# A change to a kernel

A Trainium2 kernel in raw Bass. Each change is traced through the code before it is run; then its result is given, and at the end why.

## The inputs

From the reference program:

~~~python
kernel_name = 'mk_dlrm_tower_d1_rec_r8_75e179'
~~~

The reference program's inputs, by name, type and shape:

~~~text
dense_ctx: float32 [2048, 16]
ids: int32 [2048, 40]
tbl_0: float32 [12500, 32]
tbl_1: float32 [125000, 32]
tbl_2: float32 [1000, 32]
tbl_3: float32 [1000, 32]
tbl_4: float32 [1250, 32]
tbl_5: float32 [1250, 32]
tbl_6: float32 [125000, 32]
tbl_7: float32 [1250, 32]
tbl_8: float32 [1250, 32]
tbl_9: float32 [1250, 32]
tbl_10: float32 [1250, 32]
tbl_11: float32 [12500, 32]
tbl_12: float32 [1000, 32]
tbl_13: float32 [1250, 32]
tbl_14: float32 [125000, 32]
tbl_15: float32 [1250, 32]
tbl_16: float32 [1250, 32]
tbl_17: float32 [1000, 32]
tbl_18: float32 [1250, 32]
tbl_19: float32 [1000, 32]
tbl_20: float32 [12500, 32]
tbl_21: float32 [12500, 32]
tbl_22: float32 [125000, 32]
tbl_23: float32 [12500, 32]
tbl_24: float32 [1000, 32]
tbl_25: float32 [1250, 32]
tbl_26: float32 [1250, 32]
tbl_27: float32 [125000, 32]
tbl_28: float32 [125000, 32]
tbl_29: float32 [12500, 32]
tbl_30: float32 [125000, 32]
tbl_31: float32 [1250, 32]
tbl_32: float32 [1000, 32]
tbl_33: float32 [1000, 32]
tbl_34: float32 [1000, 32]
tbl_35: float32 [1000, 32]
tbl_36: float32 [1000, 32]
tbl_37: float32 [1000, 32]
tbl_38: float32 [1000, 32]
tbl_39: float32 [1000, 32]
W_top1: float32 [32, 512]
b_top1: float32 [512]
W_top2: float32 [512, 256]
b_top2: float32 [256]
W_top3: float32 [256, 1]
L0_rec_W: float32 [780, 32, 32]
L0_rec_dense_w: float32 [780, 16]
L0_rec_dense_b: float32 [16]
L0_rec_gamma: float32 [16]
L0_rec_beta: float32 [16]
~~~

## The kernel

This version passes the check below. Parts that the changes do not touch are left out, as marked.

~~~python
import concourse.bass as bass
import concourse.mybir as mybir
from concourse.alu_op_type import AluOpType as ALU
from contextlib import ExitStack
F32 = mybir.dt.float32
F32R = mybir.dt.float32r
I32 = mybir.dt.int32
BF16 = mybir.dt.bfloat16
FP16 = mybir.dt.float16
ACT = mybir.ActivationFunctionType
AX = mybir.AxisListType
FIELDS, EMB, DENSE, BATCH = 40, 32, 16, 2048
LN_EPS = 1e-3
SLOTS = 4
GROUPS = FIELDS // SLOTS
CB = 256
BT = CB // 128
CHUNKS = BATCH // CB
GATHERS = SLOTS * BT
HID1, HID2 = 512, 256
M1, M2 = HID1 // 128, HID2 // 128
TILE = SLOTS * EMB
DIAG_B = 9 * EMB
PICK_STEPS = 2
PICKS = PICK_STEPS * SLOTS
PICK_ROWS = 1000
PICK_P = 125
PICK_V = PICK_ROWS // PICK_P
PARTS = 3
TILES = BATCH // 128
WSTAGE = 850
STAGE = 4 * WSTAGE
# ... lines 33 to 36 left out
    for step in range(GROUPS):
# ... lines 38 to 42 left out
BATCHES = batches_of_chunk()
NB = len(BATCHES)
W_WIDTH = {"full": SLOTS * TILE, "diag": 2 * (TILE + DIAG_B)}
W_START = [sum(W_WIDTH[b[0]] for b in BATCHES[:n]) for n in range(NB + 1)]
W_COLS = W_START[-1]
PIECES = W_COLS // STAGE
assert PIECES * STAGE == W_COLS and NB == 50
DIAG_WINDOW = {1: 0, 2: 2, 3: 5}
DIAG_SOURCE = {1: 3, 2: 1, 3: 2}
def first_batch(step):
    return min([n for n, b in enumerate(BATCHES) if b[3] == step], default=None)
def last_batch(step):
# ... lines 55 to 91 stand in the diff
    return min(PIECES, -(-W_START[b + 1] // STAGE) + 1)
def tower(nc, ids, pick_ids, iota, scratch, dense_ctx, tables, w_pairs, dense_w, dense_b, gamma, beta, eye, group_sum,
          w1, b1, w2, b2, w3, out):
    order = position_order()
    ctx = ExitStack()
    with ctx:
        def sb(name, shape, dt=F32):
            return ctx.enter_context(nc.sbuf_tensor(name, shape, dt))
        def sem(name):
            return ctx.enter_context(nc.semaphore(name))
        w_stack = sb("w_stack", [128, W_COLS], F32R)
# ... lines 103 to 105 left out
        dw = sb("dw", [128, NB * SLOTS, DENSE])
        index = sb("index", [128, (GROUPS - PICK_STEPS) * GATHERS], I32)
        x_rows = sb("x_rows", [128, GROUPS, BT, TILE])
        x_halves = sb("x_halves", [128, 2, BT * SLOTS, 2, 2, EMB])
        x_stack = sb("x_stack", [128, 2, SLOTS, CB], F32R)
        x_cols = sb("x_cols", [128, 2 * GROUPS, CB])
        u = sb("u", [128, U_RING, SLOTS, CB])
        ident = sb("ident", [128, 128])
        gsum = sb("gsum", [128, DENSE])
        ones = sb("ones", [1, 128])
        db_row = sb("db_row", [1, DENSE])
        gamma_b = sb("gamma_b", [128, DENSE])
        beta_b = sb("beta_b", [128, DENSE])
        w1_sb = sb("w1_sb", [2 * DENSE, HID1])
        w2_sb = sb("w2_sb", [128, M1, HID2])
        w3_sb = sb("w3_sb", [128, M2])
# ... lines 122 to 127 stand in the diff
        ln_sq = sb("ln_sq", [128, BT, DENSE])
        ln_var = sb("ln_var", [128, BT])
        ln_ve = sb("ln_ve", [128, BT])
        ln_root = sb("ln_root", [128, BT])
        ln_rstd = sb("ln_rstd", [128, BT])
        ln_z = sb("ln_z", [128, BT, DENSE])
        ln_g = sb("ln_g", [128, BT, DENSE])
        z_rows = sb("z_rows", [128, BT, 2 * DENSE])
        z_cols = sb("z_cols", [2 * DENSE, CB])
        hid = w_raw[:, :, :].rearrange("p a n -> p (a n)")
# ... lines 138 to 145 stand in the diff
        parts = pool_cols[:, 0:n_parts // 2].bitcast(BF16).rearrange("p (t v s e) -> p t v s e", t=PICKS, v=PICK_V, s=PARTS)
        pick_table = pool_cols[:, n_parts // 2:n_parts // 2 + PICKS * PICK_V * EMB].rearrange(
            "p (t v e) -> p t v e", t=PICKS, v=PICK_V)
        one_hot = [u[0:PICK_P, i, :, :].rearrange("p a n -> p (a n)").bitcast(BF16) for i in range(U_RING)]
        halves_flat = x_halves[:, :, :, :, :, :].rearrange("p s g a h e -> p (s g a h e)")
        pick_ids_sb = halves_flat[0:PICKS, 0:BATCH].bitcast(I32)
        wide_ids = [halves_flat[:, i * BATCH // 2:(i + 1) * BATCH // 2].bitcast(FP16) for i in range(2)]
# ... lines 153 to 167 stand in the diff
        w_in = sem("w_in")
        dw_in, ident_in, mlp_in = sem("dw_in"), sem("ident_in"), sem("mlp_in")
        gather_turn = sem("gather_turn")
# ... lines 171 to 177 stand in the diff
        x_hi, x_lo, x_dup = sem("x_hi"), sem("x_lo"), sem("x_dup")
        cols_tp, stack_tp = sem("cols_tp"), sem("stack_tp")
        cols_ok, stack_ok = sem("cols_ok"), sem("stack_ok")
        t_ok, u_ok, summed = sem("t_ok"), sem("u_ok"), sem("summed")
        h_out = sem("h_out")
# ... lines 183 to 194 stand in the diff
        def _(pool):
            def gather(c, step):
                if step == PICK_STEPS:
                    pool.wait_ge(index_hi, 16 * (c + 1))
# ... lines 199 to 205 stand in the diff
                    for bt in range(BT):
                        n = (step - PICK_STEPS) * GATHERS + r * BT + bt
                        pool.indirect_dma_start(
                            x_rows[:, step, bt, r * EMB:(r + 1) * EMB], None, table,
                            bass.IndirectOffsetOnAxis(ap=index[:, n:n + 1], axis=0),
                        ).then_inc(gathered[step], 16)
# ... lines 212 to 217 left out
        def _(sp):
            half = (INDEX_SPLIT - PICK_STEPS) * GATHERS
            def load_indices(c, lo):
                if not isinstance(c, int) or c > 0:
                    for step in range(INDEX_SPLIT, GROUPS) if lo else range(PICK_STEPS, INDEX_SPLIT):
                        sp.wait_ge(gathered[step], rows_in(c - 1, step))
                src = ids[bass.ds(c, 1)].rearrange("a p n -> p (a n)")
                sp.dma_start(index[:, lo * half:(lo + 1) * half],
                             src[:, lo * half:(lo + 1) * half]).then_inc(index_lo if lo else index_hi, 16)
            def load_piece(n):
                sp.dma_start(w_raw[:, n % 2, :], w_pairs[n]).then_inc(staged[n % 2], 16)
            def copy_piece(n):
                sp.wait_ge(w_lo, n + 1)
                if n == PIECES - 1:
                    sp.wait_ge(wide_ok, 4 * PICKS)
                for quarter in range(4):
                    at = n * STAGE + quarter * WSTAGE
                    for part in range(4):
                        half_of = w_high if part < 2 else w_low
                        sp.dma_start(w_stack[part * EMB:(part + 1) * EMB, at:at + WSTAGE].bitcast(F32),
                                     half_of[quarter * EMB:(quarter + 1) * EMB, :].bitcast(F32)).then_inc(w_in, 16)
                if n + 2 < PIECES:
# ... lines 240 to 246 stand in the diff
            sp.dma_start(pick_ids_sb, pick_ids).then_inc(pick_ids_in, 16)
            sp.dma_start(ident[:, :], eye).then_inc(ident_in, 16)
            for t in range(PICKS):
                sp.dma_start(pick_table[:, t], tables[pick_field(t)].rearrange("(p v) e -> p v e", v=PICK_V))\
                  .then_inc(tables_in, 16)
                if t == 0:
                    sp.dma_start(iota_sb[:, :], iota).then_inc(iota_in, 16)
# ... lines 254 to 261 stand in the diff
                                 picked[:, t % 2, chunk * BT:(chunk + 1) * BT, :]).then_inc(stored[t % 2], 16)
                if t in PIECE_AFTER:
                    copy_piece(PIECE_AFTER[t])
            for i in range(2):
# ... lines 266 to 278 stand in the diff
                for step in range(PICK_STEPS):
                    load_picked(c, step)
        @block.scalar
        def _(act):
            def split_piece(n):
# ... lines 284 to 286 left out
                nc.scalar.activation(w_high[:, :], w_raw[:, n % 2, :], ACT.Copy).then_inc(w_hi, 1)
            def widen_ids(t):
                if t >= 2:
                    act.wait_ge(hot, PICK_V * (t - 1))
                for k in range(4):
                    act.wait_ge(wide_mm, 4 * t + k + 1)
                    nc.scalar.activation(wide_ids[t % 2][:, k * 512:(k + 1) * 512],
                                         wide_ps[:, (k % 2) * 512:(k % 2 + 1) * 512], ACT.Copy).then_inc(wide_ok, 1)
            def split_table(t):
                act.wait_ge(tables_in, 16 * PICKS)
# ... lines 297 to 331 stand in the diff
                   .then_inc(dense_in, 16)
            def norm_root(c):
# ... lines 334 to 355 stand in the diff
                for b in range(NB):
                    if before is None:
                        while pieces < pieces_before(b):
                            split_piece(pieces)
                            pieces += 1
                    elif b == HSUM_AT:
                        sums_out(before)
                        load_dense(before)
                    if before is not None and b == ROOT_AT:
# ... lines 365 to 391 stand in the diff
            nc.scalar.activation(select_r, ident[0:PICKS, 0:PICKS].unsqueeze(2).to_broadcast([PICKS, PICKS, 128]),
                                 ACT.Copy).then_inc(ids_ok, 1)
            act.wait_ge(ids_ok, 2)
# ... lines 395 to 408 stand in the diff
            with act.Fori(1, CHUNKS - 1) as c:
                chunk(c, c % 2, c - 1, c + 1)
# ... lines 411 to 419 stand in the diff
            def split_piece(n):
                dve.wait_ge(w_hi, n + 1)
                nc.vector.tensor_tensor(w_low[:, :], w_raw[:, n % 2, :], w_high[:, :], ALU.subtract).then_inc(w_lo, 1)
            def split_table(t):
                dve.wait_ge(part_h, t + 1)
                nc.vector.tensor_tensor(part_rest[:, t % 2], pick_table[:, t], parts[:, t, :, 0, :],
                                        ALU.subtract).then_inc(part_hr, 1)
            def low_part(t):
                dve.wait_ge(part_m, t + 1)
                nc.vector.tensor_tensor(parts[:, t, :, 2, :], part_rest[:, t % 2], parts[:, t, :, 1, :],
                                        ALU.subtract).then_inc(part_l, 1)
            def one_hots(t, v):
                n = t * PICK_V + v
                if n >= U_RING:
                    dve.wait_ge(hot_used, n - U_RING + 1)
# ... lines 435 to 449 stand in the diff
            def multiply(c, b, parity):
                kind, q, k, step = BATCHES[b]
# ... lines 452 to 483 stand in the diff
                    op = nc.vector.tensor_reduce(ln_var[:, :], ln_sq[:, :, :], AX.X, ALU.add)
                elif n == 5:
                    op = nc.vector.tensor_scalar(ln_ve[:, :], ln_var[:, :], 1.0 / DENSE, LN_EPS, ALU.mult, ALU.add)
# ... lines 487 to 496 left out
            def chunk(c, parity, before, after):
                pieces = FIRST_PIECES
                for b in range(NB):
                    if before is None:
                        while pieces < pieces_before(b):
                            split_piece(pieces)
                            pieces += 1
# ... lines 504 to 515 stand in the diff
            low_part(0)
            for t in range(PICKS):
                dve.wait_ge(wide_ok, 4 * (t + 1))
                for v in range(PICK_V):
# ... lines 520 to 536 stand in the diff
            for n in range(LN_OPS):
# ... lines 538 to 677 stand in the diff
def pair_layout():
    out = []
    for b, (kind, q, k, _) in enumerate(BATCHES):
# ... lines 681 to 685 left out
        else:
            for g in range(2):
# ... lines 688 to 690 left out
                for s in (1, 2, 3):
                    at = w + TILE + (DIAG_WINDOW[s] + s) * EMB
# ... lines 693 to 695 left out
def kernel(**inputs):
# ... lines 697 to 705 left out
    dense_w = np.zeros((SLOTS, NB * SLOTS, DENSE), np.float32)
    for col, tile, slot, i, j in pair_layout():
# ... lines 708 to 711 left out
        dense_w[slot, tile] = dense_in[pair]
# ... lines 713 to 716 left out
    data = {
# ... lines 718 to 728 left out
        "group_sum": np.tile(np.eye(32, DENSE, dtype=np.float32), (SLOTS, 1)),
# ... lines 730 to 747 left out
~~~

## The check

Each version is built for the chip and then run in the instruction-level simulator with its race detector on. The run must end, and the outputs must be finite and agree with the reference within bounds. A version can fail by a data race, a semaphore race, a deadlock, NaN or inf, wrong values, a read of memory that it has not written, or a refusal by the build. The simulator fills memory that was never written with NaN and refuses most reads of bytes that still belong to an earlier tile.

## Change 1, to the kernel above

~~~diff
--- before.py
+++ after.py
@@ -55,37 +55,41 @@
     if step % 2 == 0:
         return first_batch(step + 1)
     return max(n for n, b in enumerate(BATCHES) if b[3] == step)
-U_RING = 3
-def u_previous(b):
-    slot = b % U_RING
+T_RING = 3
+U_RING = 4
+def slot_age(b, ring):
     n = b - 1
-    while (n % NB) % U_RING != slot:
+    while (n % NB) % ring != b % ring:
         n -= 1
     return b - n
-def places():
-    prep, tp = {}, {}
-    for step in range(2, GROUPS + 2):
-        own = [n for n, b in enumerate(BATCHES) if b[3] == min(step - 1, GROUPS - 1)]
-        a = own[0] + len(own) // 2 - 1
-        if step == GROUPS:
-            a = own[0] + 1
-        if step == GROUPS + 1:
-            a = own[-1] - 3
-        prep.setdefault(a, []).append(step)
-        tp.setdefault(own[-1] if step == GROUPS + 1 else min(a + 2, own[-1]), []).append(step)
-    return prep, tp
-PREP_AT, TP_AT = places()
+PREP = {2: (None, None, None, 0, 1), 3: (0, 0, 1, 2, 3), 4: (1, 2, 4, 5, 6), 5: (4, 5, 7, 8, 9),
+        6: (8, 10, 12, 13, 14), 7: (13, 15, 16, 18, 19), 8: (20, 22, 23, 25, 26), 9: (27, 29, 30, 32, 33),
+        10: (35, 37, 38, 41, 42), 11: (39, 40, 43, 49, 49), 12: (44, 45, 46, None, None)}
+HI, LO, COLS, STACK0, STACK1 = range(5)
+MLP_KINDS = [("rows", 0)] + [("turn", 0)] + [("layer1", m) for m in range(M1)] \
+    + [("layer2", m) for m in range(2 * M2)] + [("layer3", 0)]
+MLP_STEPS = len(MLP_KINDS)
+MLP_AT = dict(zip((10, 27, 29, 31, 34, 35, 36, 37, 39, 40, 43), range(MLP_STEPS)))
+HSUM_AT = 3
+LN_OPS = 10
+ROOT_OP = 5
+LN_AT = {12 + n + (2 if n > ROOT_OP else 0): n for n in range(LN_OPS)}
+ROOT_AT = 12 + ROOT_OP + 1
 INDEX_SPLIT = (PICK_STEPS + GROUPS) // 2
-HSUM_AT = 1
 PIECE_AFTER = {1: 0, 3: 1, 5: 2, 7: 3}
 FIRST_PIECES = len(PIECE_AFTER)
-MLP_STEPS = 2 + M1 + M2 + 1
-MLP_AT = {3: 0, 18: 1, **{20 + 2 * m: 2 + m for m in range(M1 + M2 + 1)}}
-LN_OPS = 10
-ROOT_OP = 5
-LN_AT = {5 + n + (2 if n > ROOT_OP else 0): n for n in range(LN_OPS)}
-ROOT_AT = 5 + ROOT_OP + 1
-assert max(MLP_AT) < NB - 2
+assert len(MLP_AT) == MLP_STEPS and max(LN_AT) < 27
+def steps_at(b, what):
+    return [step for step, at in sorted(PREP.items()) if at[what] == b]
+def side_uses(with_mlp, with_next):
+    out = []
+    for b in range(NB):
+        if with_mlp and b in MLP_AT:
+            out.append(("mlp", MLP_AT[b]))
+        out += [("stack", step, half) for half in (0, 1) for step in steps_at(b, STACK0 + half)
+                if step < GROUPS or with_next]
+        out += [("cols", step) for step in steps_at(b, COLS) if step < GROUPS or with_next]
+    return out
 def pick_field(t):
     return position_order()[SLOTS * (GROUPS - 1 - t // SLOTS) + t % SLOTS]
 def pieces_before(b):
@@ -122,6 +126,7 @@
         b1_sb = sb("b1_sb", [128, M1])
         b2_sb = sb("b2_sb", [128, M2])
         h_sums = sb("h_sums", [128, CB])
+        h_rows = sb("h_rows", [128, BT, DENSE])
         ln_sum = sb("ln_sum", [128, BT])
         ln_mean = sb("ln_mean", [128, BT])
         ln_cent = sb("ln_cent", [128, BT, DENSE])
@@ -138,8 +143,9 @@
         hid1 = hid[:, 0:M1 * CB].rearrange("p (m n) -> p m n", m=M1)
         hid2 = hid[:, M1 * CB:(M1 + M2) * CB].rearrange("p (m n) -> p m n", m=M2)
         y_row = sb("y_row", [1, CB])
-        picked = sb("picked", [128, 2, TILES, EMB])
-        part_rest = sb("part_rest", [PICK_P, 2, PICK_V, EMB])
+        picked = w2_sb[:, :, :].rearrange("p a n -> p (a n)").rearrange("p (i t e) -> p i t e", i=2, t=TILES)
+        part_rest = x_rows[0:PICK_P, 0:PICK_STEPS, :, :].rearrange("p i b n -> p i (b n)").rearrange(
+            "p i (v e) -> p i v e", v=PICK_V)
         iota_sb = sb("iota_sb", [128, PICK_V])
         pool_cols = x_cols[0:PICK_P, :, :].rearrange("p a n -> p (a n)")
         n_parts = PICKS * PICK_V * PARTS * EMB
@@ -153,15 +159,12 @@
         ids_r = w_stack[0:PICKS, W_COLS - BATCH:W_COLS]
         select_r = w_stack[0:PICKS, W_COLS - BATCH - PICKS * 128:W_COLS - BATCH].rearrange("k (t m) -> k t m", t=PICKS)
         assert BATCH + PICKS * 128 <= STAGE
-        t_ps = ctx.enter_context(nc.psum_tensor("t_ps", [128, 2, SLOTS, CB], F32))
-        stack_ps = ctx.enter_context(nc.psum_tensor("stack_ps", [128, SLOTS, CB], F32))
-        mlp_bank = ctx.enter_context(nc.psum_tensor("mlp_bank", [128, 512], F32))
+        t_ps = ctx.enter_context(nc.psum_tensor("t_ps", [128, T_RING, SLOTS, CB], F32))
+        side_ps = ctx.enter_context(nc.psum_tensor("side_ps", [128, 512], F32))
         h_ps = ctx.enter_context(nc.psum_tensor("h_ps", [128, 512], F32))
-        cols_ps = stack_ps[:, 0, :]
-        mlp_ps = mlp_bank[:, 0:CB]
-        picks_ps = t_ps[:, :, :, :].rearrange("p a r n -> p (a r n)").rearrange("p (k n) -> p k n", k=4)
+        picks_ps = t_ps[:, 0:2, :, :].rearrange("p a r n -> p (a r n)").rearrange("p (k n) -> p k n", k=4)
         picks_ps = picks_ps[:, :, 0:4 * PARTS * EMB].rearrange("p k (t s e) -> p k t s e", t=4, s=PARTS)
-        wide_ps = stack_ps[:, :, :].rearrange("p r n -> p (r n)")
+        wide_ps = t_ps[:, 2, :, :].rearrange("p r n -> p (r n)")
         index_hi, index_lo = sem("index_hi"), sem("index_lo")
         gathered = [sem(f"gathered{s}") for s in range(GROUPS)]
         staged = [sem(f"staged{i}") for i in range(2)]
@@ -171,7 +174,7 @@
         pick_ids_in, tables_in, iota_in = sem("pick_ids_in"), sem("tables_in"), sem("iota_in")
         ids_ok, wide_mm, wide_ok = sem("ids_ok"), sem("wide_mm"), sem("wide_ok")
         part_h, part_hr, part_m, part_l = sem("part_h"), sem("part_hr"), sem("part_m"), sem("part_l")
-        hot, hot_used, pick_sum = sem("hot"), sem("hot_used"), sem("pick_sum")
+        hot, hot_used, pick_high, pick_add, pick_sum = sem("hot"), sem("hot_used"), sem("pick_high"), sem("pick_add"), sem("pick_sum")
         stored = [sem(f"stored{i}") for i in range(2)]
         dense_in, y_out = sem("dense_in"), sem("y_out")
         w_hi, w_lo = sem("w_hi"), sem("w_lo")
@@ -183,12 +186,20 @@
         memset_ok = sem("memset_ok")
         mlp_mm, mlp_act, ln_op, root = sem("mlp_mm"), sem("mlp_act"), sem("ln_op"), sem("root")
         block = ctx.enter_context(nc.Block())
+        small = [(gsum[:, :], group_sum), (db_row[:, :], dense_b), (gamma_b[:, :], gamma.to_broadcast([128, DENSE])),
+                 (beta_b[:, :], beta.to_broadcast([128, DENSE])), (w1_sb[:, :], w1),
+                 (w2_sb[:, :, :], w2.rearrange("(k p) n -> p k n", p=128)),
+                 (w3_sb[:, :], w3), (b1_sb[:, :], b1), (b2_sb[:, :], b2)]
         def batch_no(c, b):
             return c * NB + b + 1
         def group_no(c, step):
             return c * GROUPS + step + 1
+        def stack_no(c, step, half):
+            return 2 * (c * GROUPS + step) + half + 1
         def mlp_no(c, n):
             return c * MLP_STEPS + n + 1
+        def first(c):
+            return isinstance(c, int) and c == 0
         def rows_in(c, step):
             return 16 * (c + 1) * (1 if step < PICK_STEPS else GATHERS)
         @block.gpsimd
@@ -199,7 +210,7 @@
                 if step == INDEX_SPLIT:
                     pool.wait_ge(index_lo, 16 * (c + 1))
                 if not isinstance(c, int):
-                    pool.wait_ge(stack_tp, group_no(c - 1, step))
+                    pool.wait_ge(stack_tp, stack_no(c - 1, step, 1))
                     pool.sem_inc(gather_turn, 1)
                 for r in range(SLOTS):
                     table = tables[order[SLOTS * (GROUPS - 1 - step) + r]]
@@ -240,7 +251,7 @@
                     load_piece(n + 2)
             def load_picked(c, step):
                 if not isinstance(c, int) or c > 0:
-                    sp.wait_ge(stack_tp, group_no(c - 1, step))
+                    sp.wait_ge(stack_tp, stack_no(c - 1, step, 1))
                 src = scratch[bass.ds(c, 1), step].rearrange("a p n -> p (a n)")
                 sp.dma_start(x_rows[:, step, :, :].rearrange("p b n -> p (b n)"), src).then_inc(gathered[step], 16)
             load_indices(0, 0)
@@ -254,8 +265,11 @@
             load_indices(0, 1)
             load_piece(0)
             load_piece(1)
+            for s in range(SLOTS):
+                sp.dma_start(dw[s * EMB:(s + 1) * EMB, :, :],
+                             dense_w[s:s + 1].to_broadcast([EMB, NB * SLOTS, DENSE])).then_inc(dw_in, 16)
             for t in range(PICKS):
-                sp.wait_ge(pick_sum, t + 1)
+                sp.wait_ge(pick_sum, 2 * (t + 1))
                 for chunk in range(CHUNKS):
                     dst = scratch[chunk, t // SLOTS].rearrange("p (b n) -> p b n", b=BT)
                     sp.dma_start(dst[:, :, (t % SLOTS) * EMB:(t % SLOTS + 1) * EMB],
@@ -266,13 +280,15 @@
                 sp.wait_ge(stored[i], 16 * CHUNKS * PICKS // 2)
             for step in range(PICK_STEPS):
                 load_picked(0, step)
-            for n in range(FIRST_PIECES, PIECES):
+            load_indices(1, 0)
+            copy_piece(FIRST_PIECES)
+            for step in range(PICK_STEPS):
+                load_picked(1, step)
+            load_indices(1, 1)
+            for n in range(FIRST_PIECES + 1, PIECES):
                 copy_piece(n)
-            for c in range(1, 2):
-                load_indices(c, 0)
-                load_indices(c, 1)
-                for step in range(PICK_STEPS):
-                    load_picked(c, step)
+            for dst, src in small:
+                sp.dma_start(dst, src).then_inc(mlp_in, 16)
             with sp.Fori(2, CHUNKS) as c:
                 load_indices(c, 0)
                 load_indices(c, 1)
@@ -297,35 +313,43 @@
                 nc.scalar.activation(parts[:, t, :, 0, :], pick_table[:, t], ACT.Copy).then_inc(part_h, 1)
                 act.wait_ge(part_hr, t + 1)
                 nc.scalar.activation(parts[:, t, :, 1, :], part_rest[:, t % 2], ACT.Copy).then_inc(part_m, 1)
-            def halves(c, step, parity):
+            def high_picked(t):
+                act.wait_ge(hot_used, PICK_V * (t + 1))
+                if t >= 2:
+                    act.wait_ge(stored[t % 2], 16 * CHUNKS * (t // 2))
+                own = picked[:, t % 2].rearrange("p (k t) e -> p k t e", k=4)
+                for i in range(2):
+                    ks = slice(2 * i, 2 * i + 2)
+                    nc.scalar.activation(own[:, ks], picks_ps[:, ks, :, 0, :], ACT.Copy).then_inc(pick_high, 1)
+            def high_half(c, step):
                 own = x_halves[:, step % 2]
-                q_rows = x_rows[:, step, :, :].rearrange("p b (s e) -> p (b s) e", e=EMB)
-                act.wait_ge(gathered[step], rows_in(c, step))
-                if not isinstance(c, int) or c * GROUPS + step >= 2:
-                    act.wait_ge(stack_tp, group_no(c, step) - 2)
+                rows = x_rows[:, step % GROUPS, :, :].rearrange("p b (s e) -> p (b s) e", e=EMB)
+                act.wait_ge(gathered[step % GROUPS], rows_in(c + step // GROUPS, step % GROUPS))
+                if not first(c) or step >= 2:
+                    act.wait_ge(stack_tp, stack_no(c, step - 2, 1))
                 nc.scalar.activation(own[:, :, :, 0, :].bitcast(F32R),
-                                     q_rows.unsqueeze(2).to_broadcast([128, BT * SLOTS, 2, EMB]),
+                                     rows.unsqueeze(2).to_broadcast([128, BT * SLOTS, 2, EMB]),
                                      ACT.Copy).then_inc(x_hi, 1)
-                act.wait_ge(cols_tp, group_no(c, step))
-                nc.scalar.activation(
-                    x_cols[:, bass.ds(parity * GROUPS + GROUPS - 1 - step, 1), :].rearrange("p a n -> p (a n)"),
-                    cols_ps, ACT.Copy).then_inc(cols_ok, 1)
+            def low_again(c, step):
+                own = x_halves[:, step % 2]
                 act.wait_ge(x_lo, group_no(c, step))
                 nc.scalar.activation(own[:, :, 1, 1, :].bitcast(F32R), own[:, :, 0, 1, :].bitcast(F32R),
                                      ACT.Copy).then_inc(x_dup, 1)
-            def stack(c, step):
-                act.wait_ge(stack_tp, group_no(c, step))
-                if step >= 2:
-                    act.wait_ge(t_ok, batch_no(c, last_batch(step - 2)))
-                elif not isinstance(c, int) or c > 0:
-                    act.wait_ge(t_ok, batch_no(c - 1, last_batch(GROUPS - 2 + step)))
-                nc.scalar.activation(x_stack[:, step % 2], stack_ps[:, :, :], ACT.Copy).then_inc(stack_ok, 1)
+            def cols_out(c, step, parity):
+                block_no = (parity if step < GROUPS else 1 - parity) * GROUPS + GROUPS - 1 - step % GROUPS
+                act.wait_ge(cols_tp, group_no(c, step))
+                nc.scalar.activation(x_cols[:, bass.ds(block_no, 1), :].rearrange("p a n -> p (a n)"),
+                                     side_ps[:, 0:CB], ACT.Copy).then_inc(cols_ok, 1)
+            def stack_out(c, step, half):
+                act.wait_ge(stack_tp, stack_no(c, step, half))
+                if half == 0:
+                    if step in (GROUPS, GROUPS + 1) or 2 <= step < GROUPS:
+                        act.wait_ge(t_ok, batch_no(c, last_batch(step - 2)))
+                nc.scalar.activation(x_stack[:, step % 2, 2 * half:2 * half + 2, :],
+                                     side_ps[:, :].rearrange("p (r n) -> p r n", r=2), ACT.Copy).then_inc(stack_ok, 1)
             def sums_out(c):
                 act.wait_ge(summed, batch_no(c, NB - 1))
-                for g in range(SLOTS):
-                    last = nc.scalar.activation(h_sums[32 * g:32 * g + DENSE, :],
-                                                h_ps[32 * g:32 * g + DENSE, 0:CB], ACT.Copy)
-                    last.then_inc(h_out, 1)
+                nc.scalar.activation(h_sums[:, :], h_ps[:, 0:CB], ACT.Copy).then_inc(h_out, 1)
             def load_dense(c):
                 act.dma_start(z_rows[:, :, DENSE:2 * DENSE],
                               dense_ctx[bass.ds(c, 1)].rearrange("a (b p) n -> p (a b) n", p=128))\
@@ -334,22 +358,24 @@
                 act.wait_ge(ln_op, c * LN_OPS + ROOT_OP + 1)
                 nc.scalar.activation(ln_root[:, :], ln_ve[:, :], ACT.Sqrt).then_inc(root, 1)
             def mlp_step(c, n):
-                if n == 0:
-                    return
+                kind, m = MLP_KINDS[n]
                 act.wait_ge(mlp_mm, mlp_no(c, n))
-                if n == 1:
-                    nc.scalar.activation(z_cols[:, :], mlp_ps[0:2 * DENSE, :], ACT.Copy).then_inc(mlp_act, 1)
-                elif n < 2 + M1:
-                    m = n - 2
-                    nc.scalar.activation(hid1[:, m, :], mlp_ps, ACT.Relu, bias=b1_sb[:, m:m + 1])\
-                      .then_inc(mlp_act, 1)
-                elif n < 2 + M1 + M2:
-                    m = n - 2 - M1
-                    nc.scalar.activation(hid2[:, m, :], mlp_ps, ACT.Relu, bias=b2_sb[:, m:m + 1])\
-                      .then_inc(mlp_act, 1)
+                if kind == "rows":
+                    op = nc.scalar.activation(h_rows[:, :, :], side_ps[:, 0:BT * DENSE]
+                                              .rearrange("p (b d) -> p b d", d=DENSE), ACT.Copy)
+                elif kind == "turn":
+                    op = nc.scalar.activation(z_cols[:, :], side_ps[0:2 * DENSE, 0:CB], ACT.Copy)
+                elif kind == "layer1":
+                    op = nc.scalar.activation(hid1[:, m, :], side_ps[:, 0:CB], ACT.Relu, bias=b1_sb[:, m:m + 1])
+                elif kind == "layer2":
+                    at = m % 2 * 128
+                    op = nc.scalar.activation(hid2[:, m // 2, at:at + 128], side_ps[:, 0:128], ACT.Relu,
+                                              bias=b2_sb[:, m // 2:m // 2 + 1])
                 else:
-                    nc.scalar.activation(y_row[:, :], mlp_ps[0:1, :], ACT.Copy).then_inc(mlp_act, 1)
-                    act.wait_ge(mlp_act, (MLP_STEPS - 1) * (c + 1))
+                    op = nc.scalar.activation(y_row[:, :], side_ps[0:1, 0:CB], ACT.Copy)
+                op.then_inc(mlp_act, 1)
+                if kind == "layer3":
+                    act.wait_ge(mlp_act, mlp_no(c, n))
                     act.dma_start(out[bass.ds(c, 1), :], y_row[:, :]).then_inc(y_out, 16)
             def chunk(c, parity, before, after):
                 pieces = FIRST_PIECES
@@ -365,27 +391,19 @@
                         norm_root(before)
                     if before is not None and b in MLP_AT:
                         mlp_step(before, MLP_AT[b])
-                    for step in PREP_AT.get(b, []):
-                        if step < GROUPS:
-                            halves(c, step, parity)
-                        elif after is not None:
-                            halves(after, step - GROUPS, 1 - parity)
-                    for step in TP_AT.get(b, []):
-                        if step < GROUPS:
-                            stack(c, step)
-                        elif after is not None:
-                            stack(after, step - GROUPS)
+                    for half in (0, 1):
+                        for step in steps_at(b, STACK0 + half):
+                            if step < GROUPS or after is not None:
+                                stack_out(c, step, half)
+                    for step in steps_at(b, HI):
+                        if step < GROUPS or after is not None:
+                            high_half(c, step)
+                    for step in steps_at(b, COLS):
+                        if step < GROUPS or after is not None:
+                            cols_out(c, step, parity)
+                            low_again(c, step)
                 if before is not None:
                     act.wait_ge(y_out, 16 * (before + 1))
-            small = [(gsum[:, :], group_sum), (db_row[:, :], dense_b), (gamma_b[:, :], gamma.to_broadcast([128, DENSE])),
-                     (beta_b[:, :], beta.to_broadcast([128, DENSE])), (w1_sb[:, :], w1),
-                     (w2_sb[:, :, :], w2.rearrange("(k p) n -> p k n", p=128)),
-                     (w3_sb[:, :], w3), (b1_sb[:, :], b1), (b2_sb[:, :], b2)]
-            for s in range(SLOTS):
-                act.dma_start(dw[s * EMB:(s + 1) * EMB, :, :],
-                              dense_w[s:s + 1].to_broadcast([EMB, NB * SLOTS, DENSE])).then_inc(dw_in, 16)
-            for dst, src in small:
-                act.dma_start(dst, src).then_inc(mlp_in, 16)
             act.wait_ge(pick_ids_in, 16)
             nc.scalar.activation(ids_r, pick_ids_sb, ACT.Copy).then_inc(ids_ok, 1)
             act.wait_ge(ident_in, 16)
@@ -395,14 +413,23 @@
             split_table(0)
             widen_ids(0)
             for t in range(PICKS):
+                if t >= 1:
+                    high_picked(t - 1)
                 if t + 1 < PICKS:
                     split_table(t + 1)
                     widen_ids(t + 1)
                 if t in PIECE_AFTER:
                     split_piece(PIECE_AFTER[t])
+            high_picked(PICKS - 1)
             for step in range(2):
-                halves(0, step, 0)
-                stack(0, step)
+                high_half(0, step)
+                cols_out(0, step, 0)
+                low_again(0, step)
+                for half in (0, 1):
+                    stack_out(0, step, half)
+            high_half(0, 2)
+            cols_out(0, 2, 0)
+            low_again(0, 2)
             chunk(0, 0, None, 1)
             act.wait_ge(mlp_in, 16 * len(small))
             act.wait_ge(memset_ok, 2)
@@ -411,9 +438,10 @@
             chunk(CHUNKS - 1, (CHUNKS - 1) % 2, CHUNKS - 2, None)
             sums_out(CHUNKS - 1)
             load_dense(CHUNKS - 1)
-            norm_root(CHUNKS - 1)
             for n in range(MLP_STEPS):
                 mlp_step(CHUNKS - 1, n)
+                if n == 0:
+                    norm_root(CHUNKS - 1)
             act.wait_ge(y_out, 16 * CHUNKS)
         @block.vector
         def _(dve):
@@ -435,15 +463,20 @@
                 nc.vector.tensor_scalar(one_hot[n % U_RING], wide_ids[t % 2][0:PICK_P, :],
                                         iota_sb[0:PICK_P, v:v + 1], None, ALU.is_equal).then_inc(hot, 1)
             def sum_parts(t):
-                dve.wait_ge(hot_used, PICK_V * (t + 1))
-                if t >= 2:
-                    dve.wait_ge(stored[t % 2], 16 * CHUNKS * (t // 2))
                 own = picked[:, t % 2].rearrange("p (k t) e -> p k t e", k=4)
-                nc.vector.tensor_reduce(own, picks_ps.rearrange("p k t s e -> p k t e s"), AX.X, ALU.add)\
-                  .then_inc(pick_sum, 1)
+                for i in range(2):
+                    ks = slice(2 * i, 2 * i + 2)
+                    dve.wait_ge(pick_high, 2 * t + i + 1)
+                    nc.vector.tensor_tensor(own[:, ks], own[:, ks], picks_ps[:, ks, :, 1, :],
+                                            ALU.add).then_inc(pick_add, 1)
+                for i in range(2):
+                    ks = slice(2 * i, 2 * i + 2)
+                    dve.wait_ge(pick_add, 2 * t + i + 1)
+                    nc.vector.tensor_tensor(own[:, ks], own[:, ks], picks_ps[:, ks, :, 2, :],
+                                            ALU.add).then_inc(pick_sum, 1)
             def lo_half(c, step):
                 own = x_halves[:, step % 2]
-                rows = x_rows[:, step, :, :].rearrange("p b (s e) -> p (b s) e", e=EMB)
+                rows = x_rows[:, step % GROUPS, :, :].rearrange("p b (s e) -> p (b s) e", e=EMB)
                 dve.wait_ge(x_hi, group_no(c, step))
                 nc.vector.tensor_tensor(own[:, :, 0, 1, :].bitcast(F32R), rows,
                                         own[:, :, 0, 0, :].bitcast(F32R), ALU.subtract).then_inc(x_lo, 1)
@@ -452,32 +485,31 @@
                 dve.wait_ge(t_ok, batch_no(c, b))
                 if b == first_batch(step):
                     dve.wait_ge(cols_ok, group_no(c, step))
-                if not isinstance(c, int) or c * NB + b >= U_RING:
-                    dve.wait_ge(summed, batch_no(c, b) - u_previous(b))
+                if not first(c) or b >= U_RING:
+                    dve.wait_ge(summed, batch_no(c, b) - slot_age(b, U_RING))
                 if kind == "full":
                     x = x_cols[:, bass.ds(parity * GROUPS + k, 1), :].to_broadcast([128, SLOTS, CB])
-                    nc.vector.tensor_tensor(u[:, b % U_RING], t_ps[:, b % 2], x, ALU.mult).then_inc(u_ok, 1)
+                    nc.vector.tensor_tensor(u[:, b % U_RING], t_ps[:, b % T_RING], x, ALU.mult).then_inc(u_ok, 1)
                 else:
                     x = x_cols[:, bass.ds(parity * GROUPS + q, 2), :].unsqueeze(2).to_broadcast([128, 2, 2, CB])
                     nc.vector.tensor_tensor(u[:, b % U_RING].rearrange("p (g a) n -> p g a n", a=2),
-                                            t_ps[:, b % 2].rearrange("p (g a) n -> p g a n", a=2),
+                                            t_ps[:, b % T_RING].rearrange("p (g a) n -> p g a n", a=2),
                                             x, ALU.mult).then_inc(u_ok, 1)
-            h_rows = mlp_ps[:, 0:BT * DENSE].rearrange("p (b d) -> p b d", d=DENSE)
             def over_rows(ap):
                 return ap.unsqueeze(1).to_broadcast([128, BT, DENSE])
             def over_dense(ap):
                 return ap.unsqueeze(2).to_broadcast([128, BT, DENSE])
             def norm_op(c, n):
                 if n == 0:
-                    dve.wait_ge(mlp_mm, mlp_no(c, 0))
+                    dve.wait_ge(mlp_act, mlp_no(c, 0))
                 else:
                     dve.wait_ge(ln_op, c * LN_OPS + n)
                 if n == 0:
-                    op = nc.vector.tensor_reduce(ln_sum[:, :], h_rows, AX.X, ALU.add)
+                    op = nc.vector.tensor_reduce(ln_sum[:, :], h_rows[:, :, :], AX.X, ALU.add)
                 elif n == 1:
                     op = nc.vector.tensor_scalar(ln_mean[:, :], ln_sum[:, :], 1.0 / DENSE, None, ALU.mult)
                 elif n == 2:
-                    op = nc.vector.tensor_tensor(ln_cent[:, :, :], h_rows, over_dense(ln_mean[:, :]), ALU.subtract)
+                    op = nc.vector.tensor_tensor(ln_cent[:, :, :], h_rows[:, :, :], over_dense(ln_mean[:, :]), ALU.subtract)
                 elif n == 3:
                     op = nc.vector.tensor_tensor(ln_sq[:, :, :], ln_cent[:, :, :], ln_cent[:, :, :], ALU.mult)
                 elif n == 4:
@@ -504,12 +536,10 @@
                     multiply(c, b, parity)
                     if before is not None and b in LN_AT:
                         norm_op(before, LN_AT[b])
-                    for step in PREP_AT.get(b, []):
-                        if step < GROUPS:
+                    for step in steps_at(b, LO):
+                        if step < GROUPS or after is not None:
                             lo_half(c, step)
-                        elif after is not None:
-                            lo_half(after, step - GROUPS)
-            nc.vector.memset(h_sums[:, :], 0.0).then_inc(memset_ok, 1)
+            nc.vector.memset(h_ps[:, 0:CB], 0.0).then_inc(memset_ok, 1)
             nc.vector.memset(ones[:, :], 1.0).then_inc(memset_ok, 1)
             dve.wait_ge(iota_in, 16)
             split_table(0)
@@ -520,17 +550,17 @@
                     one_hots(t, v)
                     if v == 1 and t >= 1:
                         sum_parts(t - 1)
-                    if v == 2 and t + 1 < PICKS:
+                    if v == 0 and t + 1 < PICKS:
                         split_table(t + 1)
-                    if v == 5 and t + 1 < PICKS:
+                    if v == 4 and t + 1 < PICKS:
                         low_part(t + 1)
                 if t in PIECE_AFTER:
                     split_piece(PIECE_AFTER[t])
             sum_parts(PICKS - 1)
-            for step in range(2):
+            for step in range(3):
                 lo_half(0, step)
             chunk(0, 0, None, 1)
-            dve.wait_ge(mlp_in, 16 * 9)
+            dve.wait_ge(mlp_in, 16 * len(small))
             with dve.Fori(1, CHUNKS - 1) as c:
                 chunk(c, c % 2, c - 1, c + 1)
             chunk(CHUNKS - 1, (CHUNKS - 1) % 2, CHUNKS - 2, None)
@@ -538,140 +568,162 @@
                 norm_op(CHUNKS - 1, n)
         @block.tensor
         def _(pe):
+            def side_free(c, uses, n):
+                if n > 0:
+                    use = uses[n - 1]
+                    if use[0] == "cols":
+                        pe.wait_ge(cols_ok, group_no(c, use[1]))
+                    elif use[0] == "stack":
+                        pe.wait_ge(stack_ok, stack_no(c, use[1], use[2]))
+                    else:
+                        pe.wait_ge(mlp_act, mlp_no(c - 1, use[1]))
             def transpose_rows(c, step):
-                pe.wait_ge(gathered[step], rows_in(c, step))
-                if not isinstance(c, int) or c * GROUPS + step >= 1:
-                    pe.wait_ge(stack_ok, group_no(c, step) - 1)
+                pe.wait_ge(gathered[step % GROUPS], rows_in(c + step // GROUPS, step % GROUPS))
                 for bt in range(BT):
-                    last = nc.tensor.transpose(cols_ps[:, bt * 128:(bt + 1) * 128], x_rows[:, step, bt, :], ident[:, :])
+                    last = nc.tensor.transpose(side_ps[:, bt * 128:(bt + 1) * 128], x_rows[:, step % GROUPS, bt, :],
+                                               ident[:, :])
                 last.then_inc(cols_tp, 1)
-            def transpose_halves(c, step):
+            def transpose_halves(c, step, half):
                 pe.wait_ge(x_dup, group_no(c, step))
-                pe.wait_ge(cols_ok, group_no(c, step))
-                for r in range(SLOTS):
+                for r in (0, 1):
                     for bt in range(BT):
-                        rows = x_halves[:, step % 2, bt * SLOTS + r].rearrange("p a h e -> p (a h e)")
-                        last = nc.tensor.transpose(stack_ps[:, r, bt * 128:(bt + 1) * 128], rows, ident[:, :])
+                        rows = x_halves[:, step % 2, bt * SLOTS + 2 * half + r].rearrange("p a h e -> p (a h e)")
+                        at = r * CB + bt * 128
+                        last = nc.tensor.transpose(side_ps[:, at:at + 128], rows, ident[:, :])
                 last.then_inc(stack_tp, 1)
             def products(c, b, w_ready):
                 kind, q, k, step = BATCHES[b]
                 if w_ready:
                     pe.wait_ge(w_in, 256 * w_ready)
                 if b == first_batch(step):
-                    pe.wait_ge(stack_ok, group_no(c, step))
-                if not isinstance(c, int) or c * NB + b >= 2:
-                    pe.wait_ge(u_ok, batch_no(c, b) - 2)
+                    pe.wait_ge(stack_ok, stack_no(c, step, 1))
+                if not first(c) or b >= T_RING:
+                    pe.wait_ge(u_ok, batch_no(c, b) - slot_age(b, T_RING))
                 w = W_START[b]
                 if kind == "full":
                     for r in range(SLOTS):
-                        last = nc.tensor.matmul(t_ps[:, b % 2, r], w_stack[:, w + r * TILE:w + (r + 1) * TILE],
+                        last = nc.tensor.matmul(t_ps[:, b % T_RING, r], w_stack[:, w + r * TILE:w + (r + 1) * TILE],
                                                 x_stack[:, step % 2, r], start=True, stop=True)
                 else:
                     for g, group_step in enumerate((step, step - 1)):
                         own = x_stack[:, group_step % 2]
-                        nc.tensor.matmul(t_ps[:, b % 2, 2 * g], w_stack[:, w:w + TILE], own[:, 0],
+                        nc.tensor.matmul(t_ps[:, b % T_RING, 2 * g], w_stack[:, w:w + TILE], own[:, 0],
                                          start=True, stop=True)
                         for slot in (1, 2, 3):
                             at = w + TILE + DIAG_WINDOW[slot] * EMB
-                            last = nc.tensor.matmul(t_ps[:, b % 2, 2 * g + 1], w_stack[:, at:at + TILE],
+                            last = nc.tensor.matmul(t_ps[:, b % T_RING, 2 * g + 1], w_stack[:, at:at + TILE],
                                                     own[:, DIAG_SOURCE[slot]], start=slot == 1, stop=slot == 3)
                         w += TILE + DIAG_B
                 last.then_inc(t_ok, 1)
             def sums(c, b):
                 pe.wait_ge(u_ok, batch_no(c, b))
                 if b == 0 and (not isinstance(c, int) or c > 0):
-                    pe.wait_ge(h_out, SLOTS * c)
+                    pe.wait_ge(h_out, c)
                 for r in range(SLOTS):
                     last = nc.tensor.matmul(h_ps[32 * r:32 * r + DENSE, 0:CB], dw[:, b * SLOTS + r, :],
                                             u[:, b % U_RING, r], start=b == 0, stop=b == NB - 1)
                 last.then_inc(summed, 1)
             def mlp_step(c, n):
-                if n >= 2:
-                    pe.wait_ge(mlp_act, (MLP_STEPS - 1) * c + n - 1)
-                if n == 0:
-                    pe.wait_ge(h_out, SLOTS * (c + 1))
+                kind, m = MLP_KINDS[n]
+                if n >= 1:
+                    pe.wait_ge(mlp_act, mlp_no(c, n - 1))
+                if kind == "rows":
+                    pe.wait_ge(h_out, c + 1)
                     for bt in range(BT):
-                        dst = mlp_ps[:, bt * DENSE:(bt + 1) * DENSE]
+                        dst = side_ps[:, bt * DENSE:(bt + 1) * DENSE]
                         nc.tensor.matmul(dst, h_sums[:, bt * 128:(bt + 1) * 128], gsum[:, :], start=True, stop=False)
                         last = nc.tensor.matmul(dst, ones[:, :], db_row[:, :], start=False, stop=True)
-                elif n == 1:
+                elif kind == "turn":
                     pe.wait_ge(ln_op, (c + 1) * LN_OPS)
                     pe.wait_ge(dense_in, 16 * (c + 1))
                     for bt in range(BT):
-                        last = nc.tensor.transpose(mlp_ps[0:2 * DENSE, bt * 128:(bt + 1) * 128],
+                        last = nc.tensor.transpose(side_ps[0:2 * DENSE, bt * 128:(bt + 1) * 128],
                                                    z_rows[:, bt, :], ident[:, :])
-                elif n < 2 + M1:
-                    m = n - 2
-                    last = nc.tensor.matmul(mlp_ps, w1_sb[:, m * 128:(m + 1) * 128], z_cols[:, :],
+                elif kind == "layer1":
+                    last = nc.tensor.matmul(side_ps[:, 0:CB], w1_sb[:, m * 128:(m + 1) * 128], z_cols[:, :],
                                             start=True, stop=True)
-                elif n < 2 + M1 + M2:
-                    m = n - 2 - M1
+                elif kind == "layer2":
+                    at = m % 2 * 128
                     for k in range(M1):
-                        last = nc.tensor.matmul(mlp_ps, w2_sb[:, k, m * 128:(m + 1) * 128], hid1[:, k, :],
-                                                start=k == 0, stop=k == M1 - 1)
+                        last = nc.tensor.matmul(side_ps[:, 0:128], w2_sb[:, k, m // 2 * 128:(m // 2 + 1) * 128],
+                                                hid1[:, k, at:at + 128], start=k == 0, stop=k == M1 - 1)
                 else:
                     for k in range(M2):
-                        last = nc.tensor.matmul(mlp_ps[0:1, :], w3_sb[:, k:k + 1], hid2[:, k, :],
+                        last = nc.tensor.matmul(side_ps[0:1, 0:CB], w3_sb[:, k:k + 1], hid2[:, k, :],
                                                 start=k == 0, stop=k == M2 - 1)
                 last.then_inc(mlp_mm, 1)
             def chunk(c, before, after):
+                uses = side_uses(before is not None, after is not None)
+                n = 0
+                if before is None:
+                    pe.wait_ge(cols_ok, group_no(0, 2))
+                else:
+                    pe.wait_ge(stack_ok, stack_no(c, 1, 1))
                 for b in range(NB):
                     products(c, b, -(-W_START[b + 1] // STAGE) if before is None else 0)
                     if b % 2:
-                        for behind in (3, 2):
+                        for behind in (4, 3):
                             if b >= behind:
                                 sums(c, b - behind)
                             elif before is not None:
                                 sums(before, NB + b - behind)
                     if before is not None and b in MLP_AT:
+                        side_free(c, uses, n)
                         mlp_step(before, MLP_AT[b])
-                    for step in PREP_AT.get(b, []):
-                        if step < GROUPS:
+                        n += 1
+                    for half in (0, 1):
+                        for step in steps_at(b, STACK0 + half):
+                            if step < GROUPS or after is not None:
+                                side_free(c, uses, n)
+                                transpose_halves(c, step, half)
+                                n += 1
+                    for step in steps_at(b, COLS):
+                        if step < GROUPS or after is not None:
+                            side_free(c, uses, n)
                             transpose_rows(c, step)
-                        elif after is not None:
-                            transpose_rows(after, step - GROUPS)
-                    for step in TP_AT.get(b, []):
-                        if step < GROUPS:
-                            transpose_halves(c, step)
-                        elif after is not None:
-                            transpose_halves(after, step - GROUPS)
-            def spread_ids(t):
-                for k in range(4):
+                            n += 1
+                assert n == len(uses)
+            def spread_ids(t, ks):
+                for k in ks:
                     if 4 * t + k >= 2:
                         pe.wait_ge(wide_ok, 4 * t + k - 1)
                     nc.tensor.matmul(wide_ps[:, (k % 2) * 512:(k % 2 + 1) * 512], select_r[:, t, :],
                                      ids_r[:, k * 512:(k + 1) * 512], start=True, stop=True).then_inc(wide_mm, 1)
             def pick(t):
                 pe.wait_ge(part_l, t + 1)
-                if t >= 1:
-                    pe.wait_ge(pick_sum, t)
                 for v in range(PICK_V):
                     n = t * PICK_V + v
                     pe.wait_ge(hot, n + 1)
                     rows = parts[:, t, v].rearrange("p s e -> p (s e)")
                     for i in range(TILES):
+                        if v == 0 and t >= 1 and i % (TILES // 2) == 0:
+                            pe.wait_ge(pick_sum, 2 * t - 1 + i // (TILES // 2))
                         last = nc.tensor.matmul(picks_ps[:, i // 4, i % 4].rearrange("p s e -> p (s e)"),
                                                 one_hot[n % U_RING][:, i * 128:(i + 1) * 128], rows,
                                                 start=v == 0 and i % 4 == 0, stop=v == PICK_V - 1 and i % 4 == 3)
                     last.then_inc(hot_used, 1)
+                    if v in (2, 5) and t + 1 < PICKS:
+                        spread_ids(t + 1, (0, 1) if v == 2 else (2, 3))
             pe.wait_ge(ids_ok, 2)
-            for t in range(2):
-                spread_ids(t)
+            spread_ids(0, range(4))
             for t in range(PICKS):
                 pick(t)
-                if t + 2 < PICKS:
-                    spread_ids(t + 2)
             for step in range(2):
                 transpose_rows(0, step)
-                transpose_halves(0, step)
+                pe.wait_ge(cols_ok, group_no(0, step))
+                transpose_halves(0, step, 0)
+                pe.wait_ge(stack_ok, stack_no(0, step, 0))
+                transpose_halves(0, step, 1)
+                pe.wait_ge(stack_ok, stack_no(0, step, 1))
+            transpose_rows(0, 2)
             pe.wait_ge(dw_in, 16 * SLOTS)
+            pe.wait_ge(memset_ok, 2)
             chunk(0, None, 1)
-            pe.wait_ge(mlp_in, 16 * 9)
-            pe.wait_ge(memset_ok, 2)
+            pe.wait_ge(mlp_in, 16 * len(small))
             with pe.Fori(1, CHUNKS - 1) as c:
                 chunk(c, c - 1, c + 1)
             chunk(CHUNKS - 1, CHUNKS - 2, None)
-            for b in (NB - 2, NB - 1):
+            for b in range(NB - 3, NB):
                 sums(CHUNKS - 1, b)
             for n in range(MLP_STEPS):
                 mlp_step(CHUNKS - 1, n)
~~~

### Trace

1. The diff, in order.
- Constants: `T_RING = 3`, `U_RING = 4`, `slot_age`, the `PREP` table, 11 MLP steps, `side_uses`.
- SBUF: adds `h_rows`; `picked` becomes a view of `w2_sb`, `part_rest` a view of `x_rows`.
- PSUM: `t_ps` has three slots, one `side_ps` bank replaces `stack_ps` and `mlp_bank`; `picks_ps` and `wide_ps` lie in `t_ps`.
- Semaphores: `pick_high`, `pick_add`; `stack_tp` and `stack_ok` count halves; `h_out` counts once per chunk.
- SP: takes the `dw` and `small` loads; chunk 1 loads move between pieces.
- ScalarE: `high_picked`, split preparation, one-shot `sums_out`, new `mlp_step`.
- VectorE: two adds per half in `sum_parts`, memset of `h_ps`, new `norm_op` source.
- TensorE: `side_free`, half transposes, sums lag 4 and 3, spread inside `pick`.

2. Space and shapes. `t_ps` takes 3*4*256*4 = 12 KiB, six banks; `side_ps` and `h_ps` take one each: eight banks, the PSUM size the Trainium skill gives. Each t slot is two whole banks. SBUF gains 4 KiB in `u` and 128 bytes in `h_rows`, and loses 4 KiB and 2 KiB. `w2_sb` has 4*256 = 1024 columns, and `picked` needs 2*16*32 = 1024. `part_rest` needs 8*32 = 256 per index, and `x_rows` gives BT*TILE = 256.

3. Do the new aliases lose live bytes? `load_picked(0, step)` overwrites `part_rest` only after the `stored` waits. Those rest on `pick_sum`, which rests on `hot_used`, on `part_l`, and on both readers. Gathers write steps 2 and up only. `w2` is loaded from `small` after the same waits. Closed.

4. Pick pipeline, possible cycle. At t=1, ScalarE runs `high_picked(0)`, needing `hot_used` 8 from `pick(0)`. VectorE issues one-hot 8 (waits `hot_used` 5), `split_table(2)`, one-hot 9, then `sum_parts(0)`. TensorE in `pick(1)` waits `pick_sum` 1 at i=0 and 2 at i=8; the sums free banks 0-1 and then 2-3, and i//4 picks those banks. `spread_ids(2, (0, 1))` at v=2 needs `wide_ok` 7 and 8, given by `widen_ids(1)`. At v=5 it needs 9 and 10, which `widen_ids(2)` gives after `split_table(2)`; that needs VectorE only at v=0. `low_part` at v=4 follows `part_m`. At t=3, `high_picked(2)` needs `stored[0]` 128, whose stores precede `copy_piece(0)` on SP. No cycle. Each add has one PSUM input, and `pick_add` orders the two in-place adds.

5. Are `picks_ps` and `wide_ps` free before `products`? `products(0, 0)` follows `transpose_rows(0, 0)`, which waits `gathered[0]`; SP loads that after the last stores, so after `pick_sum` 16. `wide_ps` is last read by ScalarE before `stack_out`, and TensorE waits `stack_ok`. Ordered. The one-hot bytes in `u` are released through `hot_used`, `pick_high` and `pick_sum` before any `multiply`.

6. Rings at the wrap. For `U_RING` 4, 50 mod 4 = 2: ages for b=0,1,2,3 are 2,2,6,6, then 4. For `T_RING` 3 they are 2,2,5, then 3. At b=1 TensorE sums 47 and 48 of the previous chunk, at b=3 it sums 49 and then 0. `multiply(c, 0)` needs batch 48, issued at b=1; `products(c, 3)` needs `u_ok` of b=0, which follows. `multiply(c, 1)` needs batch 49, summed at b=3 after `products(c, 3)`. Mid-chunk, `products(b)` needs `u_ok` b-3, needing sum b-7, already issued. The tail `range(NB - 3, NB)` covers 47, 48 and 49.

7. `h_out`. `sums(c, 0)` at b=3 waits `h_out >= c`. ScalarE reaches `sums_out(before)` at b=3 with its b=0..2 work depending, as far as TensorE goes, only on earlier TensorE issues. No cycle.

8. Does `sums_out` read unwritten rows of `h_ps`? `nc.vector.memset(h_ps[:, 0:CB], 0.0)` writes all 128 partitions, and TensorE waits `memset_ok` 2 before chunk 0. Each matmul writes 16 rows of its quadrant; the Trainium skill on PSUM says a start clears bits, not data, so the other 16 rows stay zero. `gsum` is zero there as well. Finite and correct.

9. `PREP` against `x_stack`. The batch order is partly left out, but s full batches per step plus one diagonal on odd steps gives 50 and W_COLS = 45*512 + 5*832 = 27200, eight pieces, matching the assert. Grouped by step, starts for steps 1..9 are 0,2,4,8,12,18,24,32,40. STACK1 positions 1,3,6,9,14,19,26,33 lie before the starts of steps 2..9. The overwrite waits, `last_batch(step - 2)`, are 0,1,4,7,12,17,24,31,40,49, at or before STACK0 positions 0,2,5,8,13,18,25,32,41,49, and TensorE issues products first in each b. No cycle.

10. `x_halves`. HI of step s waits `stack_tp` of s-2, half 1. Step 4 at b=1 meets step 2's half 1 at b=1, which ScalarE empties before HI; step 5 at 4 against 3; step 12 at 44 against 42. LO and COLS follow HI. Steps 10 to 12 map by `step // GROUPS` and `step % GROUPS` to the next chunk, and `group_no(c, 12)` equals `group_no(c + 1, 2)`. The prologue supplies step 2 of chunk 0.

11. `side_ps`, shared by four uses. Both engines take MLP, stack halves, then columns in each b, and `side_free` waits for ScalarE's read of the previous use. The chunk's last use is step 11 half 1 at b=49; the next chunk waits `stack_no(c, 1, 1)`, the same number, 2*(10c+1)+2. In chunk 0 the first wait is `cols_ok` 3, the prologue's last use. After chunk 7 the first MLP step waits `h_out` 8, which ScalarE gives after its earlier reads. No bank conflict.

12. MLP and normalization. There are 1+1+4+4+1 = 11 steps and 11 `MLP_AT` keys. Rows run at b=10, LN at 12-17 and 20-23, the root at 18, the turn at 27 waiting all ten. Layer 2 writes 128 columns per half of `hid2`. At the end ScalarE does step 0, then the root, then step 1. `h_rows` is rewritten only after the next chunk's `mlp_mm`, long after the turn waited `ln_op`.

13. SP order. `load_picked(1, 0)` follows `copy_piece(4)`, while ScalarE needs it at b=35 of chunk 0; `copy_piece(4)` rests only on an early `split_piece(4)`. `load_indices(1, 0)` waits for chunk 0 gathers only. Its row overwrite waits `stack_no(0, step, 1)`, after all three readers. `small` follows `copy_piece(7)`, and its consumers wait after chunk 0.

14. Weighing. No ordering gap, cycle, bad shape or illegal operand was found. The riskiest new access is the read `h_sums[:, :], h_ps[:, 0:CB]` over all 128 partitions, which the `h_ps` memset and TensorE's `memset_ok` wait close. Next is the shared `side_ps`, closed by `side_free`. The forecast is that the version passes; the remaining doubt is in the left-out batch order and the length of the schedule.

Verdict before the run: it passes the check (chance of passing: 83 in 100).

### Result

The version passed the check.

## Why change 1 passed

A near version deadlocked:

~~~text
DeadlockException: Deadlock detected!
simulate(): machine quiescent with 23 timeline(s) still parked — deadlock:
  core 0 I-1686: parked on SemWait { wait: SyncWait { sync_type: semaphore, id: 154, ant_name: Some("ln_op"), wait_mode: sem_ge_imm, wait_value: Some(76), wait_reg: None }, receive_overhead_ns: 8 }
  core 0 I-2787: parked on SemWait { wait: SyncWait { sync_type: semaphore, id: 153, ant_name: Some("mlp_act"), wait_mode: sem_ge_imm, wait_value: Some(78), wait_reg: None }, receive_overhead_ns: 7 }
[cut]
~~~

From that version to this one:

~~~diff
--- before.py
+++ after.py
@@ -439,7 +439,8 @@
             sums_out(CHUNKS - 1)
             load_dense(CHUNKS - 1)
-            norm_root(CHUNKS - 1)
             for n in range(MLP_STEPS):
                 mlp_step(CHUNKS - 1, n)
+                if n == 0:
+                    norm_root(CHUNKS - 1)
             act.wait_ge(y_out, 16 * CHUNKS)
         @block.vector
~~~

The place most easily broken is the tail after the last chunk, CHUNKS - 1 = 7. Change 1 moves the first normalization read from PSUM to `h_rows`, so `norm_op(7, 0)` now waits `mlp_act` at `mlp_no(7, 0)` = 7*11 + 0 + 1 = 78. Only ScalarE's `mlp_step(7, 0)`, which writes `h_rows`, raises it to 78. `norm_root(7)`, also on ScalarE, waits `ln_op` at 7*10 + 5 + 1 = 76, which VectorE reaches only after that read.

The near version put `norm_root(CHUNKS - 1)` before the loop. Its message shows waits parked on both counts, `ln_op` at 76 and `mlp_act` at 78, without naming the engines. Two other waits have the same counts: `norm_op(7, 6)` waits `ln_op` at 76, but lies behind `norm_op(7, 0)` on VectorE, and TensorE's `mlp_step(7, 1)` waits `mlp_act` at 78. Neither raises `mlp_act`, so with `norm_root(7)` first on ScalarE the cycle stands. The moved call, `if n == 0:` then `norm_root(CHUNKS - 1)`, puts the producer first.

In the kernel before change 1 the early call was safe: `norm_op` 0 waited `mlp_mm` from TensorE, and ScalarE's `mlp_step` returned at n == 0. Inside `chunk` the order also holds: rows at b = 10, root at `ROOT_AT` = 18.

The rule that decides it comes from the code's waits together with the Trainium skill's statement that ScalarE's queue is strict FIFO: an instruction cannot produce what an earlier one on its queue waits for.

The trace in hindsight. The forecast was right. Step 12 decided it: "At the end ScalarE does step 0, then the root, then step 1." That is the order the near version lacked, but the step did not give the counts 76 and 78, nor say that the first `norm_op` now waits `mlp_act`. Step 14 ranked the `h_ps` read and `side_ps` above it. Step 9 rested on a batch order inferred around left-out lines, which the assertion on `NB` and `W_COLS` supports: the inferred order gives 50 batches and 27200 columns, eight whole stages. The pass settles for the simulator the open doubts about that order and the schedule; it settles nothing about the chip, where this is not run.

To carry over. When a change moves the source of a value from one engine's semaphore to another engine's output, recheck every place outside the main loop, the tail above all, where that second engine may wait for a result of the value before producing it.
